# A change to a kernel

A Trainium2 kernel in Tile for eight cores. Each change is traced through the code before it is run; then its result is given, and at the end why.

## The inputs

From the reference program:

~~~python
kernel_name = 'mk_adj_resnorm_d1_adj_r2_240e25'
_drawn_inputs = setup_float32
def setup_float32(seed: int=0):
    np.random.seed(seed)
    _w = jnp.asarray
    def _rec_inputs():
        import jax
        import jax.numpy as jnp
        _gk = jax.random.key(0)
        x = -0.0002928 + 1 * jax.random.normal(jax.random.fold_in(_gk, 1), (3327, 512), jnp.float32)
        _w = (1.0 + jnp.arange(3327, dtype=jnp.float32)) ** (-0.5)
        _w = _w / _w.mean()
        _pij = jnp.clip(0.00120228 * _w[:, None] * _w[None, :], 0.0, 1.0)
        _a = jax.random.uniform(jax.random.fold_in(_gk, 2), (3327, 3327)) < _pij
        _af = _a.astype(jnp.float32)
        adj = _af
        return (x, adj)
    x, adj = _rec_inputs()
    def _L0_gnn_setup():
        import jax, jax.numpy as jnp
        import numpy as np
        import math
        SENT_DIM = 512
        N_SENT = 2048
        key = jax.random.key(0)
        ks = jax.random.split(key, 8)
        D = SENT_DIM
        s = 1.0 / math.sqrt(D)
        return {'sent_embed': jax.random.normal(ks[0], (N_SENT, D), dtype=jnp.float32), 'adj_tensor': jax.random.randint(ks[1], (N_SENT, N_SENT), 0, 2).astype(jnp.float32), 'W_q': jax.random.uniform(ks[2], (D, D), jnp.float32, -s, s), 'b_q': jax.random.uniform(ks[3], (D,), jnp.float32, -s, s), 'W_k': jax.random.uniform(ks[4], (D, D), jnp.float32, -s, s), 'b_k': jax.random.uniform(ks[5], (D,), jnp.float32, -s, s), 'W_v': jax.random.uniform(ks[6], (D, D), jnp.float32, -s, s), 'b_v': jax.random.uniform(ks[7], (D,), jnp.float32, -s, s)}
    _L0_gnn_all = _L0_gnn_setup()
    _L0_gnn_in = {k: v for k, v in _L0_gnn_all.items() if k in ('W_q', 'b_q', 'W_k', 'b_k', 'W_v', 'b_v')}
    del _L0_gnn_all
    return {'x': x, 'adj': adj, 'L0_gnn_W_q': _L0_gnn_in['W_q'], 'L0_gnn_b_q': _L0_gnn_in['b_q'], 'L0_gnn_W_k': _L0_gnn_in['W_k'], 'L0_gnn_b_k': _L0_gnn_in['b_k'], 'L0_gnn_W_v': _L0_gnn_in['W_v'], 'L0_gnn_b_v': _L0_gnn_in['b_v']}
def setup_float32(seed=0):
    import zlib
    import numpy as np
    out = dict(_drawn_inputs(seed))
    spreads = {}
    factors = {'L0_gnn_b_q': 28.826, 'L0_gnn_b_k': 64.0, 'L0_gnn_b_v': 3.276}
    for name, (base, spread) in spreads.items():
        noise = np.random.default_rng([zlib.crc32(name.encode()), seed]).standard_normal(out[name].shape)
        drawn = base * np.exp(spread * noise) if base else spread * noise
        out[name] = jnp.asarray(drawn.astype(out[name].dtype))
    for name, factor in factors.items():
        out[name] = (out[name] * factor).astype(out[name].dtype)
    return out
def setup_inputs():
    return {k: jnp.asarray(v).astype(jnp.bfloat16) for k, v in setup_float32(0).items()}
~~~

## The kernel

This version passes the check below. Parts that the changes do not touch are left out, as marked.

~~~python
import math
from concourse import mybir
import concourse.bass as bass
from concourse.masks import make_identity
F = mybir.dt.float32
B = mybir.dt.bfloat16
A = mybir.AluOpType
AF = mybir.ActivationFunctionType
AX = mybir.AxisListType
N = 3327
D = 512
R = 416
NT = 26
SCALE = 1.0 / math.sqrt(D)
NEG = -10000.0
DEP = mybir.DependencyInfo(mybir.DependencyClass.Sync, mybir.DependencyReason.DATA)
LOW = -3.0e38
def input_shard_spec():
    return {}
def kernel(tc, ins, outs):
    nc = tc.nc
    x, adj, out = ins["x"], ins["adj"], outs[0]
    wq, bq = ins["L0_gnn_W_q"], ins["L0_gnn_b_q"]
    wk, bk = ins["L0_gnn_W_k"], ins["L0_gnn_b_k"]
    wv, bv = ins["L0_gnn_W_v"], ins["L0_gnn_b_v"]
    groups = [list(range(8))]
    PS = bass.MemoryType.PSUM
    with (
        tc.tile_pool(name="const", bufs=1) as cp,
        tc.tile_pool(name="work", bufs=2) as wp,
        tc.tile_pool(name="ps_s", bufs=2, space=PS) as ps_s,
# ... lines 32 to 38 stand in the diff
        warm = cp.tile([128, 512], B, name="warm")
        nc.vector.memset(warm[:], 0.0)
        identf = cp.tile([128, 128], F, name="identf")
        ef = cp.tile([128, 32], F, name="ef")
        eb = cp.tile([128, 32], B, name="eb")
        ef4 = cp.tile([128, 4, 32], F, name="ef4")
        ones_b = cp.tile([1, 128], B, name="ones_b")
        one_f = cp.tile([1, 1], F, name="one_f")
        halfneg = cp.tile([128, 1], F, name="halfneg")
        nc.vector.tensor_copy(out=identf[:], in_=ident[:])
        nc.vector.tensor_reduce(
            out=ef[:], in_=identf[:].rearrange("p (g i) -> p i g", g=4), axis=AX.X, op=A.add
        )
        nc.vector.tensor_copy(out=eb[:], in_=ef[:])
        nc.gpsimd.tensor_copy(out=ef4[:], in_=ef[:, None, :].to_broadcast([128, 4, 32]))
        nc.vector.memset(ones_b[:], 1.0)
        nc.vector.memset(one_f[:], 1.0)
        nc.vector.memset(halfneg[:], -0.5)
        wqk = cp.tile([128, 8, D], B, name="wqk")
        wq_sb, wk_sb = wqk[:, 0:4, :], wqk[:, 4:8, :]
        wv_sb = cp.tile([128, 4, D], B, name="wv_sb")
        bq_sb = cp.tile([128, 4], B, name="bq_sb")
        bk_sb = cp.tile([128, 4], B, name="bk_sb")
        bv_sb = cp.tile([1, D], B, name="bv_sb")
        nc.scalar.dma_start(out=wq_sb, in_=wq.rearrange("(p c) d -> p c d", c=4))
        nc.scalar.dma_start(out=bq_sb[:], in_=bq.rearrange("(p c) -> p c", c=4))
        nc.scalar.dma_start(out=bk_sb[:], in_=bk.rearrange("(p c) -> p c", c=4))
        nc.scalar.dma_start(out=bv_sb[:], in_=bv.rearrange("(o d) -> o d", o=1))
        pid = nc.sync.partition_id()
        r0 = nc.sync.snap(pid * R)
        r3 = nc.s_assert_within(
            nc.sync.snap(r0 + 384 - pid // 7), 383, N - 32,
            skip_runtime_bounds_check_because="the core index is at most 7, and at 7 the row is 3295",
        )
        x_own = cp.tile([128, 3, D], B, name="x_own")
        x_own3 = cp.tile([32, D], B, name="x_own3")
        nc.sync.dma_start(
            out=x_own[:], in_=x[bass.ds(r0, 384), :].rearrange("(t p) d -> p t d", p=128)
        )
        nc.sync.dma_start(out=x_own3[:], in_=x[bass.ds(r3, 32), :])
        nc.sync.dma_start(out=wk_sb, in_=wk.rearrange("(p c) d -> p c d", c=4))
        adj_t = [cp.tile([128, 8 * R], B, name=f"adj{t}") for t in range(3)]
        adj3 = cp.tile([128, 2 * R], B, name="adj3")
        x_sb = cp.tile([128, NT, D], B, name="x_sb")
        x_rem = cp.tile([64, 4, D], B, name="x_rem")
# ... lines 84 to 162 stand in the diff
            i1 = cc.remote_dma_broadcast_einops(
                xB[:], xoT[:, :, 256:416], remote_sem=cc.sems[1], repeat="R p c i -> S p c R i"
            )
            tc.add_manual_dep(
                cc.last_trigger.ins, gate.ins.name, DEP, reason="the first adjacency tile goes first"
            )
            cc.wait_inc(cc.sems[0], i0, acquire=[xA[:]])
            cc.wait_inc(cc.sems[1], i1, acquire=[xB[:]])
        w_sb = cp.tile([128, 4], F, name="w_sb")
        pv = ps_m.tile([128, 512], F, name="misc")
        wt_b(pv, wk_sb, bq_sb)
        nc.vector.tensor_scalar_mul(out=w_sb[:], in0=pv[:, 0:4], scalar1=SCALE)
        qT = cp.tile([128, 4, R], B, name="qT")
        for h in range(2):
            pq = ps_s.tile([128, 2, 512], F, name="s")
            for c in range(4):
                for k in range(2):
                    m = 2 * h + k
                    nc.tensor.matmul(
                        pq[:, k, 0:R],
                        lhsT=m1[:, c, m * 128 : (m + 1) * 128],
                        rhs=xoT[:, c, :],
                        start=(c == 0),
                        stop=(c == 3),
                    )
            late_gate = nc.scalar.activation(
                out=qT[:, 2 * h, :], in_=pq[:, 0, 0:R], func=AF.Identity,
                bias=w_sb[:, 2 * h : 2 * h + 1], scale=SCALE,
            )
            nc.vector.tensor_scalar(
                out=qT[:, 2 * h + 1, :], in0=pq[:, 1, 0:R], scalar1=SCALE,
                scalar2=w_sb[:, 2 * h + 1 : 2 * h + 2], op0=A.mult, op1=A.add,
            )
        def late(**kw):
            d = nc.sync.dma_start(**kw)
# ... lines 198 to 206 stand in the diff
        late(out=x_sb[:, 16:23, :], in_=xr[256:384])
        late(out=x_sb[:, 23, :], in_=x[3168:3296, :])
        for r in range(8):
            n = 32 if r < 7 else 31
            rows = x[R * r + 384 : R * r + 384 + n, :]
            late(out=x_sb[32 * (r % 4) : 32 * (r % 4) + n, 24 + r // 4, :], in_=rows)
        late(out=adj_t[2][:, 0:N], in_=adj[bass.ds(r0 + 256, 128), :])
        late(out=wv_sb[:], in_=wv.rearrange("(c p) d -> p c d", p=128))
        for r in range(8):
            n = 32 if r < 7 else 31
            rows = x[R * r + 384 : R * r + 384 + n, :]
            late(out=x_rem[32 * (r % 2) : 32 * (r % 2) + n, r // 2, :], in_=rows)
        nc.vector.memset(adj3[96:128, 2 * R - 1 : 2 * R], 0.0)
        for g in range(4):
            n = 2 * R if g < 3 else 2 * R - 1
            late(
                out=adj3[32 * g : 32 * g + 32, 0:n],
# ... lines 224 to 241 stand in the diff
                r = 4 * k + 2 * b
                return xA[:, c, r : r + 2, :].rearrange("p r i -> p (r i)"), 512
            if k == 2:
                return xB[:, c, 4 * b : 4 * b + 4, 0:128], 512
            return xBr[:, c, :, :].rearrange("p r i -> p (r i)")[:, 0:255], 255
        def adj_view(a, k):
            v = a[:].rearrange("p (r i) -> p r i", i=R)
            if k < 2:
                return v[:, 4 * k : 4 * k + 4, 0:256], 256
# ... lines 251 to 348 stand in the diff
            )
            st = wp.tile([128, 6], F, name="st")
            nc.vector.bn_stats(out=st[0:w], in_=h[0:w])
            mv = wp.tile([128, 2], F, name="mv")
            nc.vector.bn_aggr(out=mv[0:w], in_=st[0:w])
            rs = wp.tile([128, 1], F, name="rs")
            nc.vector.tensor_scalar_add(out=rs[0:w], in0=mv[0:w, 1:2], scalar1=1e-5)
            nc.gpsimd.tensor_tensor(out=rs[0:w], in0=rs[0:w], in1=halfneg[0:w], op=A.pow)
            o = wp.tile([w, D], B, name=f"o{w}", bufs=2 if w == 128 else 1)
            nc.vector.tensor_scalar(
                out=o[:], in0=h[0:w], scalar1=mv[0:w, 0:1], scalar2=rs[0:w], op0=A.subtract, op1=A.mult
            )
            rc, sem = rcs[t], cc.sems[max(t - 1, 0)]
            inc = cc.remote_dma_broadcast_einops(rc, o[:], remote_sem=sem, repeat="R p f -> S p R f")
            cc.wait_inc(sem, inc, acquire=[rc])
            lo = 128 * t
            nc.sync.dma_start(
                out=out[0:2912, :].rearrange("(r i) d -> i r d", i=R)[lo : lo + w], in_=rc[:, 0:7, :]
            )
            if t < 3:
# ... lines 369 to 375 stand in the diff
                for c in range(4):
# ... lines 377 to 383 stand in the diff
                        start=True, stop=True,
                    )
                nc.vector.tensor_copy(
# ... lines 387 to 404 stand in the diff
                    for g in range(4):
                        if b == 0:
                            rhs = xA[:, c, 2 * g : 2 * g + 2, :].rearrange("p r i -> p (r i)")
                            dst = sp[32 * g : 32 * g + 32, 0, :]
                        elif b == 1:
                            rhs = xB[:, c, 2 * g : 2 * g + 2, 0:128]
                            dst = sp[32 * g : 32 * g + 32, 1, 0:256]
                        else:
                            rhs = xBr[:, c, 2 * g : 2 * g + 2, :].rearrange("p r i -> p (r i)")
                            dst = sp[32 * g : 32 * g + 32, 1, 256:320]
                        nc.tensor.matmul(
# ... lines 416 to 426 stand in the diff
                nc.vector.scalar_tensor_tensor(
                    out=m_sb[:, lo : lo + 2 * w].rearrange("p (r i) -> p r i", i=w),
                    in0=spf[:, lo : lo + 2 * w].rearrange("p (r i) -> p r i", i=w),
# ... lines 430 to 436 stand in the diff
            nc.tensor.transpose(pmx[0:1, 0:128], mx[:, 0:1], identf[:])
            m32 = wp.tile([1, 32], F, name="m32")
            nc.vector.tensor_reduce(
                out=m32[:], in_=pmx[0:1, 0:128].rearrange("p (g i) -> p i g", g=4), axis=AX.X, op=A.max,
                negate=True,
            )
            m128 = wp.tile([1, 4, 32], F, name="m128")
            nc.vector.tensor_copy(out=m128[:], in_=m32[:, None, :].to_broadcast([1, 4, 32]))
            return m128
        def small_exp(tt, m128):
            n = 2 * R
            pm2 = ps_m.tile([128, 512], F, name="misc")
            nc.tensor.matmul(
                pm2[:, 0:1], lhsT=m128[:].rearrange("p a b -> p (a b)"), rhs=one_f[:], start=True, stop=True
            )
            nm = wp.tile([128, 1], F, name="nm")
            nc.vector.tensor_copy(out=nm[:], in_=pm2[:, 0:1])
            P = wp.tile([128, N], B, name="P")
            ls = wp.tile([128, 4], F, name="ls")
            nc.scalar.activation(
                out=P[:, 0:n], in_=tt[:, 0:n], func=AF.Exp, bias=nm[:], scale=1.0, accum_out=ls[:, 0:1]
            )
            return P, ls
        def small_sum(ls):
            pl = ps_m.tile([128, 512], F, name="misc")
# ... lines 462 to 464 left out
            rl = wp.tile([128, 1], F, name="rl")
            nc.vector.reciprocal(out=rl[:], in_=pl[:, 0:1])
            return rl
        def T_small(P):
            pt = ps_t.tile([128, 8, 128], B, name="pt")
            for k in range(6):
                nc.tensor.transpose(pt[:, k, :], P[:, k * 128 : (k + 1) * 128], ident[:])
            nc.tensor.transpose(pt[0:64, 6, :], P[:, 768:832], ident[:])
            pT = wp.tile([128, NT, 128], B, name="pT")
            nc.vector.tensor_copy(out=pT[:, 0:6, :], in_=pt[:, 0:6, :])
            nc.vector.tensor_copy(out=pT[0:64, 6, :], in_=pt[0:64, 6, :])
            return pT
        def AX_small(ax, pT, ks):
            for k in ks:
                for g in range(4):
                    if k < 4:
                        kk, rhs = 128, x_sb[:, 2 * (2 * g + k // 2) + k % 2, :]
                    elif k < 6:
                        kk, rhs = 128, x_sb[:, 16 + 2 * g + k - 4, :]
                    else:
                        kk = 64 if g < 3 else 63
                        rhs = x_rem[0:kk, g, :]
                    nc.tensor.matmul(
# ... lines 488 to 591 stand in the diff
~~~

## The check

Each version is built for the chip and then run in the instruction-level simulator with its race detector on. The run must end, and the outputs must be finite and agree with the reference within bounds. A version can fail by a data race, a semaphore race, a deadlock, NaN or inf, wrong values, a read of memory that it has not written, or a refusal by the build. The simulator fills memory that was never written with NaN and refuses most reads of bytes that still belong to an earlier tile. Tile gives a tile its slot at its first write; tiles of one tag take their slots in the order in which the code first writes them, while other ready work may be reordered; a deadlock over slots is found when the kernel is built.

## Change 1, to the kernel above

~~~diff
--- before.py
+++ after.py
@@ -32,7 +32,9 @@
         tc.tile_pool(name="ps_t", bufs=2, space=PS) as ps_t,
         tc.tile_pool(name="ps_a", bufs=1, space=PS) as ps_a,
         tc.tile_pool(name="ps_m", bufs=1, space=PS) as ps_m,
-        tc.manual_schedule(engines={mybir.EngineType.PE, mybir.EngineType.Pool}),
+        tc.manual_schedule(engines={
+            mybir.EngineType.PE, mybir.EngineType.Pool, mybir.EngineType.DVE, mybir.EngineType.Activation,
+        }),
     ):
         ident = cp.tile([128, 128], B, name="ident")
         make_identity(nc, ident[:])
@@ -84,79 +86,78 @@
         pw = ps_m.tile([128, 512], F, name="misc")
         for k in range(10):
             nc.tensor.matmul(pw[:], lhsT=warm[:, 0:128], rhs=warm[:], start=True, stop=True)
-        def wt_b(pv, wt, bt):
-            for m in range(4):
-                for c in range(4):
-                    nc.tensor.matmul(
-                        pv[:, m : m + 1],
-                        lhsT=wt[:, c, m * 128 : (m + 1) * 128],
-                        rhs=bt[:, c : c + 1],
-                        start=(c == 0),
-                        stop=(c == 3),
-                    )
-        u_sb = cp.tile([128, 4], B, name="u_sb")
-        pu = ps_m.tile([128, 512], F, name="misc")
-        wt_b(pu, wq_sb, bk_sb)
-        nc.vector.tensor_copy(out=u_sb[:], in_=pu[:, 0:4])
-        xoT = cp.tile([128, 4, R], B, name="xoT")
-        xo3r = cp.tile([128, 4, 128], B, name="xo3r")
-        pts = [ps_t.tile([128, 8, 128], B, name="pt") for _ in range(2)]
-        pts += [ps_s.tile([128, 8, 256], B, name="s") for _ in range(2)]
-        for t in range(4):
-            w = 128 if t < 3 else 32
-            src = x_own[:, t, :] if t < 3 else x_own3[:]
-            for c in range(4):
-                nc.tensor.transpose(
-                    pts[t][:, c, 0:w], src[:, c * 128 : (c + 1) * 128], ident[0:w, 0:w]
-                )
-            eng = nc.vector.tensor_copy if t % 2 == 0 else nc.scalar.copy
-            own = eng(out=xoT[:, :, t * 128 : t * 128 + w], in_=pts[t][:, 0:4, 0:w])
-            if t == 1:
-                adj0 = nc.sync.dma_start(out=adj_t[0][:, 0:N], in_=adj[bass.ds(r0, 128), :])
-                tc.add_manual_dep(adj0.ins, own.ins.name, DEP, reason="the all-gather goes first")
-        nc.vector.tensor_copy(
-            out=xo3r[:].rearrange("p c (g i) -> p c g i", g=4),
-            in_=xoT[:, :, None, 384:416].to_broadcast([128, 4, 4, 32]),
-        )
-        c_sb = cp.tile([128, 4], F, name="c_sb")
-        pc = ps_m.tile([128, 512], F, name="misc")
-        for c in range(4):
-            nc.tensor.matmul(
-                pc[:, 4:5], lhsT=bq_sb[:, c : c + 1].to_broadcast([128, 128]), rhs=bk_sb[:, c : c + 1],
-                start=(c == 0), stop=(c == 3),
-            )
-        for t in range(4):
-            for c in range(4):
-                lhs = xoT[:, c, t * 128 : (t + 1) * 128] if t < 3 else xo3r[:, c, :]
-                nc.tensor.matmul(
-                    pc[:, t : t + 1], lhsT=lhs, rhs=u_sb[:, c : c + 1], start=(c == 0), stop=(c == 3)
-                )
-        b_sb = cp.tile([128, 1], F, name="b_sb")
-        nc.vector.tensor_copy(out=b_sb[:], in_=pc[:, 4:5])
-        nc.vector.tensor_scalar(
-            out=c_sb[:], in0=pc[:, 0:4], scalar1=b_sb[:], scalar2=SCALE, op0=A.add, op1=A.mult
-        )
-        m1 = cp.tile([128, 4, D], B, name="m1")
-        for h in range(2):
-            pm = ps_s.tile([128, 2, 512], F, name="s")
-            for k in range(2):
-                m = 2 * h + k
-                for c in range(4):
-                    nc.tensor.matmul(
-                        pm[:, k, :],
-                        lhsT=wq_sb[:, c, m * 128 : (m + 1) * 128],
-                        rhs=wk_sb[:, c, :],
-                        start=(c == 0),
-                        stop=(c == 3),
-                    )
-            if h == 0:
-                gate = nc.vector.tensor_copy(out=m1[:, 0:2, :], in_=pm[:])
-            else:
-                nc.vector.tensor_copy(out=m1[:, 2, :], in_=pm[:, 0, :])
-                nc.scalar.copy(out=m1[:, 3, :], in_=pm[:, 1, :])
         xA = cp.tile([128, 4, 8, 256], B, name="xA")
         xB = cp.tile([128, 4, 8, 160], B, name="xB")
         with tc.collective(replica_groups=groups, shared_outs=[xA[:], xB[:]], sems=2) as cc:
+            def wt_b(pv, wt, bt):
+                for m in range(4):
+                    for c in range(4):
+                        nc.tensor.matmul(
+                            pv[:, m : m + 1],
+                            lhsT=wt[:, c, m * 128 : (m + 1) * 128],
+                            rhs=bt[:, c : c + 1],
+                            start=(c == 0),
+                            stop=(c == 3),
+                        )
+            u_sb = cp.tile([128, 4], B, name="u_sb")
+            pu = ps_m.tile([128, 512], F, name="misc")
+            wt_b(pu, wq_sb, bk_sb)
+            nc.vector.tensor_copy(out=u_sb[:], in_=pu[:, 0:4])
+            xoT = cp.tile([128, 4, R], B, name="xoT")
+            xo3r = cp.tile([128, 4, 128], B, name="xo3r")
+            pts = [ps_t.tile([128, 8, 128], B, name="pt") for _ in range(2)]
+            pts += [ps_s.tile([128, 8, 256], B, name="s") for _ in range(2)]
+            for t in range(4):
+                w = 128 if t < 3 else 32
+                src = x_own[:, t, :] if t < 3 else x_own3[:]
+                for c in range(4):
+                    nc.tensor.transpose(
+                        pts[t][:, c, 0:w], src[:, c * 128 : (c + 1) * 128], ident[0:w, 0:w]
+                    )
+                eng = nc.vector.tensor_copy if t % 2 == 0 else nc.scalar.copy
+                eng(out=xoT[:, :, t * 128 : t * 128 + w], in_=pts[t][:, 0:4, 0:w])
+            own = nc.vector.tensor_copy(
+                out=xo3r[:].rearrange("p c (g i) -> p c g i", g=4),
+                in_=xoT[:, :, None, 384:416].to_broadcast([128, 4, 4, 32]),
+            )
+            adj0 = nc.sync.dma_start(out=adj_t[0][:, 0:N], in_=adj[bass.ds(r0, 128), :])
+            tc.add_manual_dep(adj0.ins, own.ins.name, DEP, reason="the all-gather goes first")
+            c_sb = cp.tile([128, 4], F, name="c_sb")
+            pc = ps_m.tile([128, 512], F, name="misc")
+            for c in range(4):
+                nc.tensor.matmul(
+                    pc[:, 4:5], lhsT=bq_sb[:, c : c + 1].to_broadcast([128, 128]), rhs=bk_sb[:, c : c + 1],
+                    start=(c == 0), stop=(c == 3),
+                )
+            for t in range(4):
+                for c in range(4):
+                    lhs = xoT[:, c, t * 128 : (t + 1) * 128] if t < 3 else xo3r[:, c, :]
+                    nc.tensor.matmul(
+                        pc[:, t : t + 1], lhsT=lhs, rhs=u_sb[:, c : c + 1], start=(c == 0), stop=(c == 3)
+                    )
+            b_sb = cp.tile([128, 1], F, name="b_sb")
+            nc.vector.tensor_copy(out=b_sb[:], in_=pc[:, 4:5])
+            nc.vector.tensor_scalar(
+                out=c_sb[:], in0=pc[:, 0:4], scalar1=b_sb[:], scalar2=SCALE, op0=A.add, op1=A.mult
+            )
+            m1 = cp.tile([128, 4, D], B, name="m1")
+            for h in range(2):
+                pm = ps_s.tile([128, 2, 512], F, name="s")
+                for k in range(2):
+                    m = 2 * h + k
+                    for c in range(4):
+                        nc.tensor.matmul(
+                            pm[:, k, :],
+                            lhsT=wq_sb[:, c, m * 128 : (m + 1) * 128],
+                            rhs=wk_sb[:, c, :],
+                            start=(c == 0),
+                            stop=(c == 3),
+                        )
+                if h == 0:
+                    gate = nc.vector.tensor_copy(out=m1[:, 0:2, :], in_=pm[:])
+                else:
+                    nc.vector.tensor_copy(out=m1[:, 2, :], in_=pm[:, 0, :])
+                    nc.scalar.copy(out=m1[:, 3, :], in_=pm[:, 1, :])
             i0 = cc.remote_dma_broadcast_einops(
                 xA[:], xoT[:, :, 0:256], remote_sem=cc.sems[0], repeat="R p c i -> S p c R i"
             )
@@ -198,9 +199,9 @@
             tc.add_manual_dep(d.ins, late_gate.ins.name, DEP, reason="the all-gather goes first")
         xr = x[0:2912, :].rearrange("(r i) d -> i r d", i=R)
         xA_sb = x_sb[:, 0:16, :].rearrange("p (r t) d -> p t r d", t=2)
+        late(out=adj_t[1][:, 0:N], in_=adj[bass.ds(r0 + 128, 128), :])
         for t in range(2):
             late(out=xA_sb[:, t, 0:4, :], in_=xr[128 * t : 128 * t + 128, 0:4])
-        late(out=adj_t[1][:, 0:N], in_=adj[bass.ds(r0 + 128, 128), :])
         for t in range(2):
             late(out=xA_sb[:, t, 4:7, :], in_=xr[128 * t : 128 * t + 128, 4:7])
         late(out=x_sb[:, 14:16, :], in_=x[2912:3168, :].rearrange("(t p) d -> p t d", p=128))
@@ -224,18 +225,20 @@
                 in_=adj[bass.ds(r3, 32), 2 * R * g : 2 * R * g + n],
             )
         xBr = cp.tile([128, 4, 8, 32], B, name="xBr")
-        nc.scalar.copy(out=xBr[:, :, 0:7, :], in_=xB[:, :, 0:7, 128:160])
-        nc.scalar.copy(out=xBr[:, :, 7, 0:31], in_=xB[:, :, 7, 129:160])
+        nc.gpsimd.tensor_copy(out=xBr[:, :, 0:7, :], in_=xB[:, :, 0:7, 128:160])
+        nc.gpsimd.tensor_copy(out=xBr[:, :, 7, 0:31], in_=xB[:, :, 7, 129:160])
         nc.gpsimd.memset(xBr[:, :, 7, 31:32], 0.0)
-        wvT = cp.tile([128, 4, D], B, name="wvT")
         def build_wvT():
+            wvT = cp.tile([128, 4, D], B, name="wvT")
             for e in range(4):
                 pt = ps_t.tile([128, 8, 128], B, name="pt")
                 for c in range(4):
                     nc.tensor.transpose(
                         pt[:, c, :], wv_sb[:, e, c * 128 : (c + 1) * 128], ident[:]
                     )
-                nc.scalar.copy(out=wvT[:, :, e * 128 : (e + 1) * 128], in_=pt[:, 0:4, :])
+                eng = nc.scalar.copy if e % 2 == 0 else nc.vector.tensor_copy
+                eng(out=wvT[:, :, e * 128 : (e + 1) * 128], in_=pt[:, 0:4, :])
+            return wvT
         CH = [(0, 1024), (1024, 2048), (2048, 3072), (3072, N)]
         def columns(c, k, b):
             if k < 2:
@@ -251,98 +254,135 @@
             if k == 2:
                 return v[:, :, 256:384], 128
             return None, 32
-        def masked_max(m, e, dst, n, acc):
+        def new_m():
+            return wp.tile([128, 1024], F, name="m_sb", bufs=3)
+        def ts(m, n):
+            e = wp.tile([128, 1024], F, name="e_sb")
             nc.vector.tensor_scalar(
                 out=e[:, 0:n], in0=m[:, 0:n], scalar1=0.0, scalar2=NEG, op0=A.is_equal, op1=A.mult
             )
+            return e
+        def ttr(m, e, dst, n, acc):
             nc.vector.tensor_tensor_reduce(
                 out=dst, in0=m[:, 0:n], in1=e[:, 0:n], scale=1.0, scalar=LOW,
                 op0=A.add, op1=A.max, accum_out=acc,
             )
-        pool_k = ((2,), (1,), (1,))
-        def S_chunk(t, k, tt, mx):
-            lo, hi = CH[k]
-            n = hi - lo
-            sp = ps_s.tile([128, 2, 512], F, name="s")
-            spf = sp[:].rearrange("p a b -> p (a b)")
-            nb = 2 if k < 3 else 1
+        class Chunk:
+            def __init__(self, t, k, tt, mx):
+                self.t, self.k, self.tt, self.mx = t, k, tt, mx
+                self.lo, self.hi = CH[k]
+                self.n = self.hi - self.lo
+            def mm(self):
+                t, k = self.t, self.k
+                self.sp = ps_s.tile([128, 2, 512], F, name="s")
+                nb = 2 if k < 3 else 1
+                for c in range(4):
+                    for b in range(nb):
+                        rhs, w = columns(c, k, b)
+                        nc.tensor.matmul(
+                            self.sp[:, b, 0:w], lhsT=qT[:, c, t * 128 : (t + 1) * 128], rhs=rhs,
+                            start=(c == 0), stop=(c == 3),
+                        )
+                return self
+            def _adj(self):
+                return adj_view(adj_t[self.t], self.k)
+            def p1(self):
+                t, k, n = self.t, self.k, self.n
+                self.m = m = new_m()
+                spf = self.sp[:].rearrange("p a b -> p (a b)")
+                def go(lo, hi, w, i1):
+                    o, i0 = m[:, lo:hi], spf[:, lo:hi]
+                    if w:
+                        o = o.rearrange("p (r i) -> p r i", i=w)
+                        i0 = i0.rearrange("p (r i) -> p r i", i=w)
+                    nc.vector.scalar_tensor_tensor(
+                        out=o, in0=i0, scalar=c_sb[:, t : t + 1], in1=i1, op0=A.add, op1=A.mult
+                    )
+                if k < 3:
+                    i1, w = self._adj()
+                    go(0, n, w, i1)
+                else:
+                    a = adj_t[t][:].rearrange("p (r i) -> p r i", i=R)
+                    go(0, 224, 32, a[:, 0:7, 384:416])
+                    go(224, 255, 0, a[:, 7, 384:415])
+                return self
+            def p1_act(self):
+                t, n = self.t, self.n
+                self.m = new_m()
+                nc.scalar.activation(
+                    out=self.m[:, 0:n], in_=self.sp[:].rearrange("p a b -> p (a b)")[:, 0:n],
+                    func=AF.Identity, bias=c_sb[:, t : t + 1], scale=1.0,
+                )
+                return self
+            def p1_pool(self):
+                i1, w = self._adj()
+                mv = self.m[:, 0 : self.n].rearrange("p (r i) -> p r i", i=w)
+                nc.gpsimd.tensor_tensor(out=mv, in0=mv, in1=i1, op=A.mult)
+                return self
+            def ts(self):
+                self.e = ts(self.m, self.n)
+                return self
+            def ttr(self):
+                ttr(self.m, self.e, self.tt[:, self.lo : self.hi], self.n, self.mx[:, self.k : self.k + 1])
+                return self
+        class Rows:
+            def __init__(self, t):
+                self.tt = wp.tile([128, N], F, name="tt")
+                self.mx = wp.tile([128, 4], F, name="mx")
+                self.ch = [Chunk(t, k, self.tt, self.mx) for k in range(4)]
+            def negmax(self, n=4):
+                self.nm = wp.tile([128, 1], F, name="nm")
+                nc.vector.tensor_reduce(out=self.nm[:], in_=self.mx[:, 0:n], axis=AX.X, op=A.max, negate=True)
+                return self.nm
+            def exp_begin(self):
+                self.P = wp.tile([128, N], B, name="P")
+                self.ls = wp.tile([128, 4], F, name="ls")
+            def exp(self, k, nm=None):
+                lo, hi = CH[k]
+                nm = self.nm if nm is None else nm
+                nc.scalar.activation(
+                    out=self.P[:, lo:hi], in_=self.tt[:, lo:hi], func=AF.Exp, bias=nm[:], scale=1.0,
+                    accum_out=self.ls[:, k : k + 1],
+                )
+            def sums(self):
+                l = wp.tile([128, 1], F, name="l")
+                nc.vector.tensor_reduce(out=l[:], in_=self.ls[:], axis=AX.X, op=A.add)
+                self.rl = wp.tile([128, 1], F, name="rl")
+                nc.vector.reciprocal(out=self.rl[:], in_=l[:])
+            def pt_begin(self):
+                self.pT = wp.tile([128, NT, 128], B, name="pT")
+                self.pts = {}
+            def T(self, g):
+                b = 8 * g
+                pt = self.pts[g] = ps_t.tile([128, 8, 128], B, name="pt")
+                for k in range(min(8, NT - b)):
+                    lo = (b + k) * 128
+                    hi = min(lo + 128, N)
+                    nc.tensor.transpose(pt[0 : hi - lo, k, :], self.P[:, lo:hi], ident[:])
+            def evac(self, g, eng):
+                b, pt, pT = 8 * g, self.pts[g], self.pT
+                if g < 3:
+                    eng(out=pT[:, b : b + 8, :], in_=pt[:])
+                else:
+                    eng(out=pT[:, b, :], in_=pt[:, 0, :])
+                    eng(out=pT[0:127, b + 1, :], in_=pt[0:127, 1, :])
+            def AX(self, ax, g, first=0, last=NT - 1):
+                for j in range(8 * g, min(8 * g + 8, NT)):
+                    k = 128 if j < NT - 1 else 127
+                    nc.tensor.matmul(
+                        ax[:], lhsT=self.pT[0:k, j, :], rhs=x_sb[0:k, j, :], start=(j == first),
+                        stop=(j == last),
+                    )
+        def y_mm(t, aT):
+            w = 128 if t < 3 else 32
+            y = ps_m.tile([128, 512], F, name="misc") if t < 3 else new_ax()
+            nc.tensor.matmul(y[0:w], lhsT=ones_b[:, 0:w], rhs=bv_sb[:], start=True, stop=False)
             for c in range(4):
-                for b in range(nb):
-                    rhs, w = columns(c, k, b)
-                    nc.tensor.matmul(
-                        sp[:, b, 0:w], lhsT=qT[:, c, t * 128 : (t + 1) * 128], rhs=rhs,
-                        start=(c == 0), stop=(c == 3),
-                    )
-            m_sb = wp.tile([128, 1024], F, name="m_sb", bufs=3)
-            e_sb = wp.tile([128, 1024], F, name="e_sb")
-            a = adj_t[t][:].rearrange("p (r i) -> p r i", i=R)
-            def p1(o, i0, i1):
-                nc.vector.scalar_tensor_tensor(
-                    out=o, in0=i0, scalar=c_sb[:, t : t + 1], in1=i1, op0=A.add, op1=A.mult
-                )
-            if k in pool_k[t]:
-                i1, w = adj_view(adj_t[t], k)
-                mv = m_sb[:, 0:n].rearrange("p (r i) -> p r i", i=w)
-                nc.scalar.activation(
-                    out=m_sb[:, 0:n], in_=spf[:, 0:n], func=AF.Identity, bias=c_sb[:, t : t + 1], scale=1.0
-                )
-                nc.gpsimd.tensor_tensor(out=mv, in0=mv, in1=i1, op=A.mult)
-            elif k < 3:
-                i1, w = adj_view(adj_t[t], k)
-                p1(
-                    m_sb[:, 0:n].rearrange("p (r i) -> p r i", i=w),
-                    spf[:, 0:n].rearrange("p (r i) -> p r i", i=w), i1,
-                )
-            else:
-                p1(
-                    m_sb[:, 0:224].rearrange("p (r i) -> p r i", i=32),
-                    spf[:, 0:224].rearrange("p (r i) -> p r i", i=32), a[:, 0:7, 384:416],
-                )
-                p1(m_sb[:, 224:255], spf[:, 224:255], a[:, 7, 384:415])
-            masked_max(m_sb, e_sb, tt[:, lo:hi], n, mx[:, k : k + 1])
-        def softmax_begin():
-            return wp.tile([128, N], F, name="tt"), wp.tile([128, 4], F, name="mx")
-        def exp_chunks(tt, P, ls, nm, ks):
-            for k in ks:
-                lo, hi = CH[k]
-                nc.scalar.activation(
-                    out=P[:, lo:hi], in_=tt[:, lo:hi], func=AF.Exp, bias=nm[:], scale=1.0,
-                    accum_out=ls[:, k : k + 1],
-                )
-        def neg_max(mx):
-            nm = wp.tile([128, 1], F, name="nm")
-            nc.vector.tensor_reduce(out=nm[:], in_=mx, axis=AX.X, op=A.max, negate=True)
-            return nm
-        def softmax_end(tt, mx):
-            nm = neg_max(mx[:])
-            P = wp.tile([128, N], B, name="P")
-            ls = wp.tile([128, 4], F, name="ls")
-            exp_chunks(tt, P, ls, nm, range(4))
-            l = wp.tile([128, 1], F, name="l")
-            nc.vector.tensor_reduce(out=l[:], in_=ls[:], axis=AX.X, op=A.add)
-            rl = wp.tile([128, 1], F, name="rl")
-            nc.vector.reciprocal(out=rl[:], in_=l[:])
-            return P, rl
-        def T_chunk(P, pT, b):
-            cnt = min(8, NT - b)
-            pt = ps_t.tile([128, 8, 128], B, name="pt")
-            for k in range(cnt):
-                lo = (b + k) * 128
-                hi = min(lo + 128, N)
-                nc.tensor.transpose(pt[0 : hi - lo, k, :], P[:, lo:hi], ident[:])
-            if cnt == 8:
-                eng = nc.vector.tensor_copy if b == 0 else nc.scalar.copy
-                eng(out=pT[:, b : b + 8, :], in_=pt[:])
-            else:
-                nc.scalar.copy(out=pT[:, b, :], in_=pt[:, 0, :])
-                nc.scalar.copy(out=pT[0:127, b + 1, :], in_=pt[0:127, 1, :])
-        def AX_chunk(ax, pT, b, first=0, last=NT - 1):
-            for j in range(b, min(b + 8, NT)):
-                k = 128 if j < NT - 1 else 127
-                nc.tensor.matmul(
-                    ax[:], lhsT=pT[0:k, j, :], rhs=x_sb[0:k, j, :], start=(j == first), stop=(j == last)
-                )
-        def finish(cc, t, y_ps, x_res, w):
+                nc.tensor.matmul(y[0:w], lhsT=aT[:, c, 0:w], rhs=wvT[:, c, :], start=False, stop=(c == 3))
+            return y
+        def finish(cc, t, y_ps):
+            w = 128 if t < 3 else 32
+            x_res = x_own[:, t, :] if t < 3 else x_own3[:]
             h = wp.tile([128, D], F, name="h", bufs=1)
             nc.vector.scalar_tensor_tensor(
                 out=h[0:w], in0=y_ps[0:w], scalar=0.0, in1=x_res, op0=A.max, op1=A.add
@@ -369,7 +409,7 @@
                 nc.sync.dma_start(out=out[2912 + lo : 2912 + lo + w, :], in_=rc[:, 7, :])
             else:
                 nc.sync.dma_start(out=out[N - 31 : N, :], in_=rc[1:32, 7, :])
-        def project_T(axn, w):
+        def a_T(axn, w):
             aT = wp.tile([128, 4, 128], B, name="aT")
             if w == 128:
                 pab = ps_t.tile([128, 8, 128], B, name="pt")
@@ -377,7 +417,7 @@
                     nc.tensor.transpose(pab[:, c, :], axn[:, c * 128 : (c + 1) * 128], ident[:])
                 nc.scalar.copy(out=aT[:], in_=pab[:, 0:4, :])
             else:
-                pa = ps_m.tile([128, 512], F, name="misc")
+                pa = ps_t.tile([128, 512], F, name="pt")
                 for c in range(4):
                     nc.tensor.matmul(
                         pa[:, c * 32 : (c + 1) * 32], lhsT=axn[:, c * 128 : (c + 1) * 128], rhs=eb[:],
@@ -387,18 +427,11 @@
                     out=aT[:, :, 0:w], in_=pa[:, 0:128].rearrange("p (c i) -> p c i", c=4)
                 )
             return aT
-        def project_y(cc, t, aT):
-            w = 128 if t < 3 else 32
-            y = ps_m.tile([128, 512], F, name="misc")
-            nc.tensor.matmul(y[0:w], lhsT=ones_b[:, 0:w], rhs=bv_sb[:], start=True, stop=False)
-            for c in range(4):
-                nc.tensor.matmul(y[0:w], lhsT=aT[:, c, 0:w], rhs=wvT[:, c, :], start=False, stop=(c == 3))
-            finish(cc, t, y, x_own[:, t, :] if t < 3 else x_own3[:], w)
         def AX_end(ax, rl):
             axn = wp.tile([128, D], B, name="axn")
             nc.scalar.activation(out=axn[:], in_=ax[:], func=AF.Copy, scale=rl[:])
             return axn
-        def S_small():
+        def S_small_mm():
             sp = ps_s.tile([128, 2, 512], F, name="s")
             for c in range(4):
                 for b in range(3):
@@ -416,11 +449,12 @@
                             dst, lhsT=qT[:, c, 384:416], rhs=rhs, start=(c == 0 and b < 2),
                             stop=(c == 3), tile_position=(0, 32 * g), skip_group_check=(b > 0),
                         )
+            return sp
+        def S_small_max(sp):
             spf = sp[:].rearrange("p a b -> p (a b)")
             tt = wp.tile([128, N], F, name="tt")
             mx = wp.tile([128, 4], F, name="mx")
-            m_sb = wp.tile([128, 1024], F, name="m_sb", bufs=3)
-            e_sb = wp.tile([128, 1024], F, name="e_sb")
+            m_sb = new_m()
             a3 = adj3[:].rearrange("p (r i) -> p r i", i=R)
             n = 2 * R
             for lo, w, i0 in ((0, 256, 0), (512, 128, 256), (768, 32, 384)):
@@ -430,7 +464,7 @@
                     scalar=c_sb[:, 3:4], in1=a3[:, :, i0 : i0 + w], op0=A.add, op1=A.mult,
                 )
             nc.vector.memset(m_sb[96:128, n - 1 : n], LOW)
-            masked_max(m_sb, e_sb, tt[:, 0:n], n, mx[:, 0:1])
+            ttr(m_sb, ts(m_sb, n), tt[:, 0:n], n, mx[:, 0:1])
             return tt, mx
         def small_max(mx):
             pmx = ps_m.tile([128, 512], F, name="misc")
@@ -488,104 +522,161 @@
                         ax[32 * g : 32 * g + 32, :], lhsT=pT[0:kk, k, 32 * g : 32 * g + 32], rhs=rhs,
                         start=(k == 0), stop=(k == 6), tile_position=(0, 32 * g),
                     )
-        def new_pT():
-            return wp.tile([128, NT, 128], B, name="pT")
         def new_ax():
             return ps_a.tile([128, 512], F, name="ax")
+        act, dve = nc.scalar.copy, nc.vector.tensor_copy
         rcs = [wqk[:]]
         for ap in (xA[:, 0:2], xA[:, 2:4], xB[0:32].rearrange("p c r i -> p (c r i)")[:, 0 : 8 * D]):
             flat = ap if len(ap.shape) == 2 else ap.rearrange("p c r i -> p (c r i)")
             rcs.append(flat.rearrange("p (r f) -> p r f", f=D))
-        tt, mx = softmax_begin()
-        P = wp.tile([128, N], B, name="P")
-        ls = wp.tile([128, 4], F, name="ls")
-        S_chunk(0, 0, tt, mx)
-        S_chunk(0, 1, tt, mx)
-        nm0 = neg_max(mx[:, 0:2])
-        exp_chunks(tt, P, ls, nm0, (0, 1))
-        S_chunk(0, 2, tt, mx)
-        S_chunk(0, 3, tt, mx)
-        nm = neg_max(mx[:])
-        exp_chunks(tt, P, ls, nm, (2, 3))
+        r0_, r1_ = Rows(0), Rows(1)
+        a, b = r0_.ch, r1_.ch
+        a[0].mm()
+        a[0].p1().ts()
+        a[1].mm()
+        a[1].p1()
+        a[0].ttr()
+        a[1].ts().ttr()
+        nm0 = r0_.negmax(2)
+        b[0].mm()
+        b[0].p1_act()
+        b[0].p1_pool()
+        r0_.exp_begin()
+        r0_.exp(0)
+        r0_.exp(1)
+        a[2].mm()
+        a[3].mm()
+        a[2].p1().ts()
+        a[3].p1()
+        a[2].ttr()
+        a[3].ts().ttr()
+        nm = r0_.negmax()
+        r0_.pt_begin()
+        r0_.T(0)
+        r0_.evac(0, act)
+        b[1].mm()
+        r0_.T(1)
+        r0_.exp(2)
+        r0_.exp(3)
         corr = wp.tile([128, 1], F, name="corr")
         nc.scalar.activation(out=corr[:], in_=nm0[:], func=AF.Exp, bias=nm[:], scale=-1.0)
-        pT, ax = new_pT(), new_ax()
-        nxt = softmax_begin()
-        S_chunk(1, 0, *nxt)
-        T_chunk(P, pT, 0)
-        T_chunk(P, pT, 8)
-        S_chunk(1, 1, *nxt)
-        AX_chunk(ax, pT, 0, 0, 15)
-        S_chunk(1, 2, *nxt)
-        AX_chunk(ax, pT, 8, 0, 15)
+        r0_.evac(1, act)
+        b[0].ts()
+        b[1].p1()
+        b[0].ttr()
+        b[1].ts()
+        ax = new_ax()
+        r0_.AX(ax, 0, 0, 15)
+        b[2].mm()
+        b[2].p1()
+        b[1].ttr()
+        b[2].ts()
+        r0_.AX(ax, 1, 0, 15)
         ax_a = wp.tile([128, D], F, name="h", bufs=1)
-        nc.scalar.copy(out=ax_a[:], in_=ax[:])
-        S_chunk(1, 3, *nxt)
-        P1, rl1 = softmax_end(*nxt)
-        nxt = softmax_begin()
-        S_chunk(2, 0, *nxt)
+        act(out=ax_a[:], in_=ax[:])
+        b[3].mm()
+        b[3].p1()
+        b[2].ttr()
+        b[3].ts().ttr()
+        r1_.negmax()
+        r0_.T(2)
+        r0_.evac(2, act)
+        r0_.T(3)
+        r0_.evac(3, act)
+        r2_ = Rows(2)
+        c = r2_.ch
+        c[0].mm()
+        r1_.exp_begin()
+        for k in range(4):
+            r1_.exp(k)
+        c[0].p1().ts()
         ax = new_ax()
-        T_chunk(P, pT, 16)
-        T_chunk(P, pT, 24)
-        S_chunk(2, 1, *nxt)
-        AX_chunk(ax, pT, 16, 16)
-        AX_chunk(ax, pT, 24, 16)
+        r0_.AX(ax, 2, 16)
+        r0_.AX(ax, 3, 16)
         l = wp.tile([128, 1], F, name="l")
         l2 = wp.tile([128, 2], F, name="l2")
         nc.vector.tensor_reduce(
-            out=l2[:], in_=ls[:].rearrange("p (a b) -> p a b", b=2), axis=AX.X, op=A.add
+            out=l2[:], in_=r0_.ls[:].rearrange("p (a b) -> p a b", b=2), axis=AX.X, op=A.add
         )
         nc.vector.scalar_tensor_tensor(
             out=l[:], in0=l2[:, 0:1], scalar=corr[:], in1=l2[:, 1:2], op0=A.mult, op1=A.add
         )
         rl = wp.tile([128, 1], F, name="rl")
         nc.vector.reciprocal(out=rl[:], in_=l[:])
+        c[0].ttr()
         nc.vector.scalar_tensor_tensor(
             out=ax_a[:], in0=ax_a[:], scalar=corr[:], in1=ax[:], op0=A.mult, op1=A.add
         )
         axn = wp.tile([128, D], B, name="axn")
         nc.scalar.activation(out=axn[:], in_=ax_a[:], func=AF.Copy, scale=rl[:])
-        P, rl = P1, rl1
+        c[1].mm()
+        c[1].p1().ts().ttr()
+        r1_.sums()
         with tc.collective(replica_groups=groups, shared_outs=rcs[0:1], sems=1) as cc:
-            pT, ax = new_pT(), new_ax()
-            T_chunk(P, pT, 0)
-            T_chunk(P, pT, 8)
-            S_chunk(2, 2, *nxt)
-            build_wvT()
-            AX_chunk(ax, pT, 0)
-            aT = project_T(axn, 128)
-            S_chunk(2, 3, *nxt)
-            P2, rl2 = softmax_end(*nxt)
-            T_chunk(P, pT, 16)
-            AX_chunk(ax, pT, 8)
-            project_y(cc, 0, aT)
-            nxt = S_small()
+            r1_.pt_begin()
+            ax = new_ax()
+            r1_.T(0)
+            r1_.evac(0, act)
+            r1_.T(1)
+            r1_.evac(1, act)
+            c[2].mm()
+            c[2].p1().ts()
+            wvT = build_wvT()
+            r1_.AX(ax, 0)
+            aT = a_T(axn, 128)
+            r1_.T(2)
+            r1_.evac(2, act)
+            c[3].mm()
+            c[3].p1()
+            c[2].ttr()
+            c[3].ts().ttr()
+            r2_.negmax()
+            r2_.exp_begin()
+            r1_.AX(ax, 1)
+            y = y_mm(0, aT)
+            r2_.exp(0)
+            r2_.exp(1)
+            finish(cc, 0, y)
+            sp3 = S_small_mm()
+            tt3, mx3 = S_small_max(sp3)
         with tc.collective(replica_groups=groups, shared_outs=rcs[1:], sems=3) as cc:
-            T_chunk(P, pT, 24)
-            AX_chunk(ax, pT, 16)
-            AX_chunk(ax, pT, 24)
-            axn = AX_end(ax, rl)
-            P, rl = P2, rl2
-            pT, ax = new_pT(), new_ax()
-            T_chunk(P, pT, 0)
-            T_chunk(P, pT, 8)
-            m128 = small_max(nxt[1])
-            aT = project_T(axn, 128)
-            AX_chunk(ax, pT, 0)
-            P3, ls3 = small_exp(nxt[0], m128)
-            project_y(cc, 1, aT)
-            T_chunk(P, pT, 16)
-            T_chunk(P, pT, 24)
-            AX_chunk(ax, pT, 8)
+            r1_.T(3)
+            r1_.evac(3, act)
+            r2_.exp(2)
+            r2_.exp(3)
+            r1_.AX(ax, 2)
+            r1_.AX(ax, 3)
+            axn = AX_end(ax, r1_.rl)
+            r2_.sums()
+            r2_.pt_begin()
+            ax = new_ax()
+            r2_.T(0)
+            r2_.evac(0, dve)
+            r2_.T(1)
+            m128 = small_max(mx3)
+            aT = a_T(axn, 128)
+            r2_.evac(1, act)
+            r2_.AX(ax, 0)
+            P3, ls3 = small_exp(tt3, m128)
+            y = y_mm(1, aT)
+            r2_.T(2)
+            r2_.evac(2, act)
+            r2_.T(3)
+            r2_.evac(3, act)
+            finish(cc, 1, y)
+            r2_.AX(ax, 1)
             rl3 = small_sum(ls3)
             pT3 = T_small(P3)
-            AX_chunk(ax, pT, 16)
-            AX_chunk(ax, pT, 24)
-            axn = AX_end(ax, rl)
+            r2_.AX(ax, 2)
+            r2_.AX(ax, 3)
+            axn = AX_end(ax, r2_.rl)
             ax3 = new_ax()
             AX_small(ax3, pT3, range(0, 4))
-            aT = project_T(axn, 128)
+            aT = a_T(axn, 128)
             AX_small(ax3, pT3, range(4, 7))
-            project_y(cc, 2, aT)
+            y = y_mm(2, aT)
             axn = AX_end(ax3, rl3)
-            project_y(cc, 3, project_T(axn, 32))
+            aT = a_T(axn, 32)
+            finish(cc, 2, y)
+            y = y_mm(3, aT)
+            finish(cc, 3, y)
~~~

### Trace

1. Hunks, in order.
 - The `manual_schedule` engine set gains DVE and Activation, so four queues now follow code order.
 - `tc.collective(... sems=2)` opens before `wt_b`; `adj0` now depends on the `xo3r` copy.
 - `late(out=adj_t[1]...)` moves up.
 - The `xBr` copies move from ACT to Pool; `wvT` is created inside `build_wvT`, with evacuations alternating ACT and DVE.
 - Chunk code becomes classes `Chunk` and `Rows`; tags `m_sb` (3), `e_sb` (2), `tt`, `mx`, `nm`, `P`, `ls`, `pT` (2 each), `s` (2), `pt` (2).
 - `y_mm` is split from `finish`; row tile 3 takes `ax` instead of `misc`; the small `pa` takes tag `pt`.
 - The driver sequence is rewritten.

2. Names. Inside method `ts`, `ts(self.m, self.n)` resolves to the kernel's function, because class scope is invisible inside a method. The same holds for `ttr`, and for `AX.X` inside `negmax` although `Rows` has a method `AX`. Kernel-level `a, b` and `c = r2_.ch` are not overwritten later: the only later top-level loop uses `k`. `wvT = build_wvT()` is assigned before the first `y_mm(0, aT)`. Every new name is bound before use.

3. Prologue slots under fixed order. `pts` takes two `pt` and two `s` tiles, written t=0..3. `pm` h=0 needs the `s` slot of `pts[2]`, read by the DVE copy of t=2; h=1 needs `pts[3]`, read by the ACT copy of t=3. Both copies precede. `pq` follows the `m1` copies. `misc` goes pw, pu, pc, pv, each read before the next first write. `xo3r` reads `xoT` 384:416, written by ACT at t=3, and `own` is that copy; `adj0` is recorded after it. No back edge appears.

4. Could opening the first collective early expose `xA` or `xB`? Both are fresh tiles, first read by `columns` and the `xBr` copies after `cc.wait_inc(..., acquire=...)`. The source `xoT` is written before `i0`. Plain compute and `nc.sync.dma_start` already sit inside the later collectives. The internals of `tc.collective` are not printed.

5. Pool `xBr` copies: SBUF to SBUF in bf16, so the rule that GpSimd cannot touch PSUM is respected. Slices 0:7, then row 7 columns 0:31, then a memset of 31:32 fill everything. They wait for `xB`; `b[0].p1_pool()` stands behind them on Pool. DVE needs that result only at `b[0].ts()`, and PE needs `xBr` at `a[3].mm()`. The chain xB, Pool, PE, DVE is one-way. `p1_pool` multiplies fp32 `m` by an adjacency view of 4x256 = 1024 elements, all SBUF.

6. Chunk shapes. k=0,1: width 256, 4 rows, n=1024. k=2: 8 rows of 128. k=3: `go(0, 224, 32, ...)` covers 7 rows of 32, and `go(224, 255, 0, a[:, 7, 384:415])` covers 31 elements against 31. PSUM columns 0:255 are written by the single `b=0` matmul group. The sole PSUM operand of each DVE op is `spf`.

7. `m_sb`, three slots, in DVE and ACT order: a0 writes m1, a1 writes m2; `a[0].ttr()` and `a[1].ts().ttr()` end both. b0 writes m3 on ACT. a2 writes m4 and a3 writes m5, while m1 and m2 are finished. Then come `b[0].ts()`, `b[1].p1()`, `b[0].ttr()`. Does m6 (`b[1].p1`) want the slot of b0, whose last reader is the later `b[0].ttr()` on the same queue? With strict rotation it would, since m6 falls on m3's position, and DVE would lock. Tile, however, allocates from a pool of free slots at first write, and the slots of m4 and m5 are ended by `a[2].ttr()` and `a[3].ts().ttr()`, both earlier on DVE. Live tiles are b0 and b1 only, two of three. Afterwards at most two are live: b1 with b2, b2 with b3, c2 with c3. The suspicion closes on the free pool; it remains the most sensitive place.

8. `e_sb`, two slots: a0 ends before a1's; a2 ends before a3's; b0 ends at `b[0].ttr()` before `b[1].ts()`; `b[1].ttr()` precedes `b[2].ts()`. Never more than one is live.

9. PSUM `s`: a2 and a3 are open together, after a0, a1 and b0 have been read. b1.mm follows both `p1` calls, b2.mm follows b1.p1, and so on to `S_small_mm`. `pt`: r0 T(0) is evacuated before T(1), T(1) before T(2). In the third collective r2.T(1) is still held when `a_T` takes a `pt`; T(0) was evacuated by `r2_.evac(0, dve)`, so one slot is free, and `a_T` copies its own out at once. T(2) then follows `r2_.evac(1, act)`. Byte size of `pa`, 512 x 4 = 2048, equals 8 x 128 x 2. The bank total stays 4+2+1+1 = 8.

10. `misc` and `ax`: y(0) lives from `y_mm(0)` to `finish(cc, 0, y)` with no other `misc` between. y(1) spans r2.T(2) and T(3), and `small_sum` comes after `finish(cc, 1, y)`. y(2) spans `a_T(axn, 32)`, which now uses `pt`. y(3) takes `ax` after `AX_end(ax3, rl3)` has read ax3. The first r0 `ax` is read by `act(out=ax_a[:], ...)` before the second, and the second by the DVE combine before r1's.

11. SBUF two-slot tags.
 - `tt`: c0.ttr reuses r0's after `r0_.exp(3)`; tt3 reuses r1's after the four r1 exps.
 - `nm`: nm0 last read by `corr`, ahead of `r1_.negmax()`; r2's follows `exp(3)` of r0; the small one follows r1's exps.
 - `P`: r2.exp(0) follows r0.T(3); P3 follows r1.T(3). `pT`: r2.evac(0) follows r0.AX(3); pT3 follows r1.AX(3).
 - `ls`: r0's is read by the `l2` reduce before `r2_.exp(0)`; r1's by `r1_.sums()` before ls3.
 - `rl`: r2's is written after the first one scaled axn; rl3 after `AX_end(ax, r1_.rl)`.
 - `h`, one slot: `ax_a` ends at the axn activation, before `finish(cc, 0, y)`.

12. Values. `exp(0)` and `exp(1)` use nm0 because `self.nm` is replaced only by the second `negmax()`. `corr` = exp(-nm0 + nm) = exp(max01 - max). The pairs of `ls` are combined with `corr`, and `ax_a` gets the same factor. Accumulation groups are 0..15 and 16..25. The last transposed block is 3200:3327, 127 partitions, matched by `evac` and by `k = 127`. All consumers agree with the former algebra.

13. Shared outputs. `wqk` is last read by `wt_b(pv, wk_sb, ...)`, long before the second collective. The `xA` and `xB` readers end at `S_small_mm()`, before the third one opens. Semaphore indices max(t-1, 0) give 0 in the second collective and 0, 1, 2 in the third, as each `sems` count allows. `finish(0)` sits inside the second block; 1, 2 and 3 sit inside the third.

14. Weighing. No fault is closed against the code. The riskiest new access is the first write by `b[1].p1()` with b0's `m_sb` still held; `a[2].ttr()` and `a[3].ts().ttr()` leave free slots ahead of it. The remaining risk is a build deadlock there under another slot policy, or unseen collective behaviour. The forecast is a pass.

Verdict before the run: it passes the check (chance of passing: 82 in 100).

### Result

The version passed the check.

## Why change 1 passed

A near version deadlocked:

~~~text
concourse.bass_interp.DeadlockException: Deadlock detected!
Tile misc_972 (needed by I-973, InstMatmult from kernel.py::422) is waiting for a slot of tag 'misc' (without tag= or offset=, a tile's tag is its name) of pool 'ps_m' (bufs=1); all of that tag's slots are held by misc_963.
If the tiles on a line above must be live at the same time, raise bufs= for their tag or give some of them another tag.
Core 0, ins I-974, InstMatmult from kernel.py::422 deadlocked waiting for instruction I-973, InstMatmult from kernel.py::422 to start in instruction I-974
[cut]
~~~

From that version to this one:

~~~diff
--- before.py
+++ after.py
@@ -376,5 +376,5 @@
         def y_mm(t, aT):
             w = 128 if t < 3 else 32
-            y = ps_m.tile([128, 512], F, name="misc")
+            y = ps_m.tile([128, 512], F, name="misc") if t < 3 else new_ax()
             nc.tensor.matmul(y[0:w], lhsT=ones_b[:, 0:w], rhs=bv_sb[:], start=True, stop=False)
             for c in range(4):
@@ -418,5 +418,5 @@
                 nc.scalar.copy(out=aT[:], in_=pab[:, 0:4, :])
             else:
-                pa = ps_m.tile([128, 512], F, name="misc")
+                pa = ps_t.tile([128, 512], F, name="pt")
                 for c in range(4):
                     nc.tensor.matmul(
~~~

The easiest place to break is the tail, where `y = y_mm(2, aT)` fills the only `misc` slot, `aT = a_T(axn, 32)` follows after `axn = AX_end(ax3, rl3)`, and `finish(cc, 2, y)`, the reader of that slot, comes after.

In the near version the small branch of `a_T` had `pa = ps_m.tile([128, 512], F, name="misc")`. Its first matmul needed a second `misc` slot of a pool with `bufs=1`. The message names that matmul, I-973, waiting for misc_972 while misc_963 holds the slot. misc_963 is the `y` of row tile 2: in code order it is the last `misc` tile first written before `pa`, and the only one whose read comes later.

The added `manual_schedule` entry keeps DVE in code order. The DVE copy of `pa` into `aT` therefore stands before the `scalar_tensor_tensor` in `finish` that reads `y`. The matmul waits for the slot, the copy waits for the matmul, and the read that frees the slot waits behind the copy.

Now `pa` is `ps_t.tile([128, 512], F, name="pt")`. Both `pt` slots are free by then: the last transposes, those of `T_small` and those of the preceding `a_T` each have their copies earlier in code. 512 x 4 = 2048 bytes is one bank, the size of 8 x 128 x 2.

The rule, one live `misc` tile under fixed engine order, comes from the code and the message.

On a chip. No chip run of this version is shown, and a pass in the simulator leaves that open.

The trace in hindsight. The forecast was right. Step 10 decided it: "y(2) spans `a_T(axn, 32)`, which now uses `pt`". It did not follow the DVE order that makes the old tag a cycle, but the closing fact is the true one.

Step 3 is false in "each read before the next first write": `pw` of the warm-up matmuls is never read in the printed code. Only `pu`, `pc` and `pv` are; `pw` is released after its own matmuls.

Step 7 rested on a guess about free-pool slots for `m_sb`; the result shows that no slot deadlock arises there. Step 4 left the internals of `tc.collective` open; the pass settles that the early opening builds and runs in the simulator.

To carry over. When engines are put in fixed code order, check for each single-buffer PSUM tag whether another tile of that tag is first written between a tile's write and its last read, and whether that read stands behind a reader of the new tile on the same engine.
